# A change to a kernel

A Trainium2 kernel in raw Bass. Each change is traced through the code before it is run; then its result is given, and at the end why.

## The inputs

From the reference program:

~~~python
kernel_name = 'mk_gnn_ffn_d2_gnn_r32_0a91ad'
~~~

The reference program's inputs, by name, type and shape:

~~~text
x: float32 [3125, 256]
src: int32 [50000]
dst: int32 [50000]
edge_type_16: int32 [50000]
L0_gnn_W_self: float32 [3, 256, 256]
L0_gnn_W_neigh: float32 [3, 256, 256]
L0_gnn_bias: float32 [3, 256]
L0_ffn_gamma: float32 [256]
L0_ffn_beta: float32 [256]
L0_ffn_Wr: float32 [256, 8]
L0_ffn_br: float32 [8]
L0_ffn_W1: float32 [8, 256, 512]
L0_ffn_b1: float32 [8, 512]
L0_ffn_W2: float32 [8, 512, 256]
L0_ffn_b2: float32 [8, 256]
L1_gnn_relvectors: float32 [16, 256]
L1_gnn_w_ih: float32 [768, 256]
L1_gnn_w_hh: float32 [768, 256]
L1_gnn_b_ih: float32 [768]
L1_gnn_b_hh: float32 [768]
L1_ffn_gate_w: float32 [256, 16]
L1_ffn_gate_b: float32 [16]
L1_ffn_w1: float32 [16, 256, 512]
L1_ffn_b1: float32 [16, 512]
L1_ffn_w2: float32 [16, 512, 256]
L1_ffn_b2: float32 [16, 256]
L1_ffn_gamma: float32 [256]
L1_ffn_beta: float32 [256]
~~~

## The kernel

This version passes the check below. Parts that the changes do not touch are left out, as marked.

~~~python
from contextlib import ExitStack, contextmanager
import numpy as np
import concourse.bass as bass
from concourse import mybir
F32 = mybir.dt.float32
F16 = mybir.dt.float16
I32 = mybir.dt.int32
ALU = mybir.AluOpType
ACT = mybir.ActivationFunctionType
AX = mybir.AxisListType
P = 128
N_NODES = 3125
D = 256
KD = D // P
N_EDGES = 50000
N_REL = 16
NT = -(-N_NODES // P)
NP = NT * P
LAST = N_NODES - (NT - 1) * P
ET = -(-N_EDGES // P)
# ... lines 21 to 28 stand in the diff
LAYERS = 3
# ... lines 30 to 37 stand in the diff
    pass
class Plan:
    pass
def max_tiles(experts):
    return 2 * NP // P + experts
@contextmanager
def semaphores(nc, tag):
    held = []
    def sem(name):
        held.append(nc.alloc_semaphore(tag + name))
        return held[-1]
    yield sem
    nc.clear_and_free_semaphores(held)
    nc.all_engine_barrier()
def at_start(k):
    return isinstance(k, int) and k == 0
def tile_loop(engine, step):
    step(0, 0)
    step(0, 1)
    with engine.Fori(1, NT // 2) as k:
        step(k, 0)
        step(k, 1)
    step(NT // 2, 0)
def rows(t):
    return bass.ds(t * P, P)
def uses(b):
    return NT // 2 + (1 - b)
# ... lines 65 to 98 stand in the diff
        with nc.Block() as block:
            @block.sync
            def _(sp):
                sp.wait_ge(padded, 1)
                for a, n in enumerate(names):
                    sp.dma_start(raw[:, a, 0:FG, :], ins[n][0:FG * P * P].rearrange(
                        "(g p e) -> p g e", g=FG, p=P)).then_inc(loaded, 16)
                    sp.dma_start(raw[0:REST, a, FG, :], ins[n][FG * P * P:FULL_ET * P].rearrange(
                        "(p e) -> p e", e=P)).then_inc(loaded, 16)
                    sp.dma_start(raw[REST:REST + 1, a, FG, 0:EDGE_TAIL], ins[n][FULL_ET * P:N_EDGES].rearrange(
# ... lines 109 to 152 stand in the diff
                nc.vector.scalar_tensor_tensor(inside[:], ps_low[:], last_node[:, 0:1], key[:], ALU.is_le, ALU.mult)
                dve.drain()
                nc.vector.scalar_tensor_tensor(key[:], inside[:], -1000.0, number[:], ALU.mult, ALU.add)
                dve.drain()
                nc.vector.tensor_reduce(left[:], key[:], AX.X, ALU.min)
                dve.drain()
                nc.vector.tensor_scalar(col[:, 0:1], left[:], 1000.0, float(ET - 1), ALU.add, ALU.min)
                nc.vector.scalar_tensor_tensor(key[:], number[:], 1.0, inside[:], ALU.add, ALU.mult)
                dve.drain()
                nc.vector.tensor_reduce(after[:], key[:], AX.X, ALU.max)
                dve.drain()
                nc.vector.scalar_tensor_tensor(left[:], col[:, 0:1], -1.0, after[:], ALU.mult, ALU.add)
                dve.drain()
                nc.vector.tensor_scalar(left_i[:], left[:], -1.0, None, ALU.add)
                dve.drain()
                nc.vector.tensor_scalar(left_i[:], left_i[:], 1, None, ALU.arith_shift_right)
                dve.drain()
                nc.vector.tensor_scalar(col[:, 1:2], left_i[:], 1.0, 1.0, ALU.max, ALU.add).then_inc(counted, 1)
# ... lines 171 to 209 stand in the diff
                sp.wait_ge(zeroed, 1)
                sp.dma_start(dr.x0[0:N_NODES, :], ins["x"]).then_inc(filled, 16)
                sp.dma_start(dr.x0[N_NODES:NP, :], zeros[0:NP - N_NODES, :]).then_inc(filled, 16)
                with sp.Fori(0, dr.slots.shape[0] // P) as q:
                    sp.dma_start(dr.slots[rows(q), :], zeros[:]).then_inc(filled, 16)
                sp.wait_ge(filled, 16 * (2 + dr.slots.shape[0] // P))
# ... lines 216 to 239 stand in the diff
                nc.vector.reciprocal(degree[:], degree[:])
                dve.drain()
                nc.vector.tensor_tensor(cst.inv_deg[:], degree[:], some[:], ALU.mult)
# ... lines 243 to 280 stand in the diff
    nc.vector.bn_aggr(small[:, 6:8], small[:, 0:6])
    dve.drain()
    nc.vector.tensor_scalar(small[:, 8:9], small[:, 7:8], EPS, None, ALU.add).then_inc(var_ready, 1)
    dve.wait_ge(std_ready, count)
    nc.vector.reciprocal(small[:, 10:11], small[:, 9:10])
    dve.drain()
    return nc.vector.tensor_scalar(out, src, small[:, 6:7], small[:, 10:11], ALU.subtract, ALU.mult)
def project(nc, ins, cst, dr, layer, source, parts):
    norm = layer == 0
    with ExitStack() as ctx:
        tag = f"proj{layer}_"
        sb = lambda n, s, d=F32: ctx.enter_context(nc.sbuf_tensor(tag + n, s, d))
        sem = ctx.enter_context(semaphores(nc, tag))
# ... lines 294 to 301 left out
        ps_t = [ctx.enter_context(nc.psum_tensor(tag + f"ps_t{b}", [P, KD, P], F32)) for b in range(2)]
        ps_o = [ctx.enter_context(nc.psum_tensor(tag + f"ps_o{b}", [P, 2 * D], F32)) for b in range(2)]
# ... lines 304 to 307 left out
        turned, hT_ready, product = sem("turned"), sem("hT_ready"), sem("product")
        hi_ready, rest_ready, own_ready, lo_ready = sem("hi_ready"), sem("rest_ready"), sem("own_ready"), sem("lo_ready")
        with nc.Block() as block:
            @block.sync
            def _(sp):
# ... lines 313 to 316 left out
                def step(k, b):
                    t = k * 2 + b
                    if not at_start(k):
                        sp.wait_ge(normed if norm else turned, t - 1)
                    sp.dma_start(h[b][:], source[rows(t), :]).then_inc(h_loaded[b], 16)
                tile_loop(sp, step)
            @block.tensor
            def _(pe):
                pe.wait_ge(w_loaded, 16 * (2 * KD + 1))
                def step(k, b):
                    t = k * 2 + b
                    if norm:
                        pe.wait_ge(normed, t + 1)
                    else:
                        pe.wait_ge(h_loaded[b], (k + 1) * 16)
                    for c in range(KD):
                        last = nc.tensor.transpose(ps_t[b][:, c, :], hn[b][:, c * P:(c + 1) * P], cst.ident[:])
                    last.then_inc(turned, 1)
                    pe.wait_ge(hT_ready, t + 1)
                    if not at_start(k):
                        pe.wait_ge(own_ready, t - 1)
                    for c in range(KD):
                        last = nc.tensor.matmul(ps_o[b][:], hT[b][:, c, :], weights[:, c, :],
                                                start=c == 0, stop=c == KD - 1)
                    last.then_inc(product, 1)
                tile_loop(pe, step)
            @block.scalar
            def _(act):
                def step(k, b):
                    t = k * 2 + b
                    if norm:
                        act.wait_ge(var_ready, t + 1)
                        nc.scalar.activation(small[:, 9:10], small[:, 8:9], ACT.Sqrt).then_inc(std_ready, 1)
                    act.wait_ge(turned, t + 1)
                    nc.scalar.copy(hT[b][:], ps_t[b][:]).then_inc(hT_ready, 1)
                    act.wait_ge(product, t + 1)
                    nc.scalar.copy(parts[:, bass.ds(t, 1), 0:D].rearrange("p a d -> p (a d)"),
                                   ps_o[b][:, D:2 * D]).then_inc(hi_ready, 1)
                tile_loop(act, step)
            @block.vector
            def _(dve):
                def load_norm(k, b):
                    t = k * 2 + b
                    dve.wait_ge(h_loaded[b], (k + 1) * 16)
                    if not at_start(k):
                        dve.wait_ge(turned, t - 1)
                    normalize(nc, dve, hn[b][:], h[b][:], small, var_ready, std_ready, t + 1).then_inc(normed, 1)
                def step(k, b):
                    t = k * 2 + b
                    if norm:
                        load_norm(k, b)
                    dve.wait_ge(product, t + 1)
                    dve.wait_ge(hi_ready, t + 1)
                    if not at_start(k):
                        dve.wait_ge(lo_ready, t - 1)
                    nc.vector.tensor_tensor(rest[b][:], ps_o[b][:, D:2 * D],
                                            parts[:, bass.ds(t, 1), 0:D].rearrange("p a d -> p (a d)"),
                                            ALU.subtract).then_inc(rest_ready, 1)
                    if not at_start(k):
                        dve.wait_ge(stored[b], k * 16)
                    dve.wait_ge(w_loaded, 16 * (2 * KD + 1))
                    nc.vector.tensor_tensor(own[b][:], ps_o[b][:, 0:D], bias[:], ALU.add).then_inc(own_ready, 1)
# ... lines 379 to 381 left out
                def step(k, b):
                    t = k * 2 + b
                    pool.wait_ge(rest_ready, t + 1)
                    nc.gpsimd.tensor_tensor(parts[:, bass.ds(t, 1), D:2 * D].rearrange("p a d -> p (a d)"),
                                            rest[b][:], cst.lo_scale[:], ALU.mult).then_inc(lo_ready, 1)
                    pool.wait_ge(own_ready, t + 1)
                    pool.dma_start(dr.own[rows(t), :], own[b][:]).then_inc(stored[b], 16)
# ... lines 389 to 391 left out
def aggregate(nc, ins, cst, dr, tag, parts, target, relu=False, residual=None, relations=False):
    with ExitStack() as ctx:
        sb = lambda n, s, d=F32: ctx.enter_context(nc.sbuf_tensor(tag + n, s, d))
        sem = ctx.enter_context(semaphores(nc, tag))
        own = [sb(f"own{b}", [P, D]) for b in range(2)]
        before = [sb(f"before{b}", [P, D]) for b in range(2)] if residual is not None else None
        total = [sb(f"total{b}", [P, D]) for b in range(2)]
        out = [sb(f"out{b}", [P, D]) for b in range(2)]
        ps = [ctx.enter_context(nc.psum_tensor(tag + f"ps{b}", [P, 2 * D], F32)) for b in range(2)]
        loaded = [sem(f"loaded{b}") for b in range(2)]
        stored = [sem(f"stored{b}") for b in range(2)]
        summed, taken, ready, rel_ready = sem("summed"), sem("taken"), sem("ready"), sem("rel_ready")
        if relations:
# ... lines 405 to 407 left out
            ps_rel = [ctx.enter_context(nc.psum_tensor(tag + f"ps_rel{b}", [N_REL, BANK], F32)) for b in range(2)]
            v_loaded, rel_copied, rel_turned = sem("v_loaded"), sem("rel_copied"), sem("rel_turned")
        per_tile = 1 + (residual is not None)
        with nc.Block() as block:
            @block.sync
            def _(sp):
# ... lines 414 to 416 left out
                def step(k, b):
                    t = k * 2 + b
                    if not at_start(k):
                        sp.wait_ge(ready, t - 1)
                    sp.dma_start(own[b][:], dr.own[rows(t), :]).then_inc(loaded[b], 16)
                    if residual is not None:
                        sp.dma_start(before[b][:], residual[rows(t), :]).then_inc(loaded[b], 16)
                tile_loop(sp, step)
            @block.tensor
            def _(pe):
                if relations:
                    pe.wait_ge(v_loaded, 16)
                def step(k, b):
                    t = k * 2 + b
                    if relations:
                        pe.wait_ge(rel_copied, t + 1)
                        nc.tensor.transpose(ps_rel[b][:, 0:P], rel_in[b][:], cst.ident[:]).then_inc(rel_turned, 1)
                    if not at_start(k):
                        pe.wait_ge(taken, t - 1)
                    for s in range(NT):
                        last = nc.tensor.matmul(ps[b][:], cst.counts[:, bass.ds(t, 1), s, :].rearrange("p a n -> p (a n)"),
                                                parts[:, s, :], start=s == 0, stop=s == NT - 1 and not relations,
                                                skip_group_check=True)
                    if relations:
                        pe.wait_ge(rel_ready, t + 1)
                        last = nc.tensor.matmul(ps[b][:, 0:D], rel_T[b][:], vectors[:], start=False, stop=True,
                                                skip_group_check=True)
                    last.then_inc(summed, 1)
                tile_loop(pe, step)
            @block.scalar
            def _(act):
                def step(k, b):
                    t = k * 2 + b
                    if relations:
                        if not at_start(k):
                            act.wait_ge(rel_turned, t - 1)
                        nc.scalar.copy(rel_in[b][:], cst.rel_count[:, bass.ds(t, 1), 0:N_REL].rearrange(
                            "p a r -> p (a r)")).then_inc(rel_copied, 1)
                        act.wait_ge(rel_turned, t + 1)
                        if not at_start(k):
                            act.wait_ge(summed, t - 1)
                        nc.scalar.copy(rel_T[b][:], ps_rel[b][:, 0:P]).then_inc(rel_ready, 1)
# ... lines 459 to 461 left out
            def _(dve):
                def step(k, b):
                    t = k * 2 + b
                    dve.wait_ge(summed, t + 1)
                    if not at_start(k):
                        dve.wait_ge(stored[b], k * 16)
                    if relations:
                        nc.vector.tensor_copy(total[b][:], ps[b][:, 0:D])
                        dve.drain()
                        nc.vector.scalar_tensor_tensor(out[b][:], ps[b][:, D:2 * D], 1.0 / LO_SCALE, total[b][:],
                                                       ALU.mult, ALU.add).then_inc(taken, 1)
# ... lines 473 to 475 left out
                    nc.vector.scalar_tensor_tensor(total[b][:], ps[b][:, D:2 * D], 1.0 / LO_SCALE, total[b][:],
                                                   ALU.mult, ALU.add).then_inc(taken, 1)
                    dve.drain()
                    dve.wait_ge(loaded[b], (k + 1) * (16 * per_tile))
                    last = nc.vector.scalar_tensor_tensor(out[b][:], total[b][:], cst.inv_deg[:, bass.ds(t, 1)], own[b][:],
                                                          ALU.mult, ALU.add)
                    if relu:
                        dve.drain()
                        last = nc.vector.tensor_scalar(out[b][:], out[b][:], 0.0, None, ALU.max)
                    if residual is not None:
                        dve.drain()
                        last = nc.vector.tensor_tensor(out[b][:], out[b][:], before[b][:], ALU.add)
# ... lines 488 to 491 left out
                def step(k, b):
                    t = k * 2 + b
                    pool.wait_ge(taken if relations else ready, t + 1)
                    pool.dma_start(target[rows(t), :], out[b][:]).then_inc(stored[b], 16)
# ... lines 496 to 498 left out
def route(nc, cst, dr, tag, source, experts, router, router_bias, gamma, beta, tokens, plan):
    norms = 2 if gamma is not None else 1
    with ExitStack() as ctx:
        sb = lambda n, s, d=F32: ctx.enter_context(nc.sbuf_tensor(tag + n, s, d))
        sem = ctx.enter_context(semaphores(nc, tag))
        pb = lambda n, s: ctx.enter_context(nc.psum_tensor(tag + n, s, F32))
        E = experts
        weights = sb("router", [P, KD, E])
        bias = sb("bias", [P, E])
        scale, shift = (sb("gamma", [P, D]), sb("beta", [P, D])) if gamma is not None else (None, None)
# ... lines 509 to 518 left out
        key = sb("key", [P, NT, E])
# ... lines 520 to 523 left out
        upto = sb("upto", [P, E, NT])
        tiles = sb("tiles", [P, E])
        tiles_i = sb("tiles_i", [P, E], I32)
        ends = sb("ends", [P, E])
        ones = sb("ones_e", [P, E])
        base = sb("base", [P, E])
# ... lines 530 to 534 left out
        w_loaded, consts = sem("w_loaded"), sem("consts")
        loaded = [sem(f"loaded{b}") for b in range(2)]
        var_ready, std_ready, normed, kept = sem("var_ready"), sem("std_ready"), sem("normed"), sem("kept")
        turned, xT_ready, scored, logit_ready = sem("turned"), sem("xT_ready"), sem("scored"), sem("logit_ready")
# ... lines 539 to 542 left out
        with nc.Block() as block:
# ... lines 544 to 550 left out
                def step(k, b):
                    t = k * 2 + b
                    if not at_start(k):
                        sp.wait_ge(normed, t - 1)
                    sp.dma_start(x[b][:], source[rows(t), :]).then_inc(loaded[b], 16)
# ... lines 556 to 558 left out
                def step(k, b):
                    t = k * 2 + b
                    for n in range(norms):
                        act.wait_ge(var_ready, t * norms + n + 1)
                        nc.scalar.activation(small[:, 9:10], small[:, 8:9], ACT.Sqrt).then_inc(std_ready, 1)
                    act.wait_ge(turned, t + 1)
                    nc.scalar.copy(xT[b][:], ps_t[b][:]).then_inc(xT_ready, 1)
# ... lines 566 to 569 left out
            def _(pe):
                pe.wait_ge(w_loaded, 16 * n_w)
                def step(k, b):
                    t = k * 2 + b
                    pe.wait_ge(normed, t + 1)
                    for c in range(KD):
                        last = nc.tensor.transpose(ps_t[b][:, c, :], xn[b][:, c * P:(c + 1) * P], cst.ident[:])
                    last.then_inc(turned, 1)
                    pe.wait_ge(xT_ready, t + 1)
                    if not at_start(k):
                        pe.wait_ge(logit_ready, t - 1)
                    for c in range(KD):
                        last = nc.tensor.matmul(ps_l[b][:, 0:E], xT[b][:, c, :], weights[:, c, :],
                                                start=c == 0, stop=c == KD - 1)
                    last.then_inc(scored, 1)
# ... lines 585 to 678 left out
                def step(k, b):
                    t = k * 2 + b
                    pool.wait_ge(normed, t + 1)
                    nc.gpsimd.tensor_copy(tokens[:, bass.ds(t, 1), :].rearrange("p a d -> p (a d)"),
                                          xn[b][:]).then_inc(kept, 1)
# ... lines 684 to 691 left out
def run_experts(nc, cst, dr, tag, experts, w1, b1, w2, b2, function, plan):
    with ExitStack() as ctx:
        sb = lambda n, s, d=F32: ctx.enter_context(nc.sbuf_tensor(tag + n, s, d))
        sem = ctx.enter_context(semaphores(nc, tag))
        pb = lambda n, s: ctx.enter_context(nc.psum_tensor(tag + n, s, F32))
        E = experts
# ... lines 698 to 721 left out
        with nc.Block() as block:
# ... lines 723 to 753 left out
            def _(pe):
# ... lines 755 to 762 left out
                def step(e, k, b, start, end):
                    with pe.Fori(start, end) as q:
                        pe.wait_ge(w_loaded[b], k * 32 + 32)
                        pe.wait_ge(xT_ready, q + 1)
                        for c in range(KH):
                            for i in range(KD):
                                last = nc.tensor.matmul(ps_h[c][:, 0:P], up[b][:, i, c * P:(c + 1) * P], xT[:, i, :],
# ... lines 770 to 773 left out
                        for c in range(KH):
                            pe.wait_ge(hT_ready, q * KH + (c + 1))
                            last = nc.tensor.matmul(ps_y[:, 0:D], hT[:, c, :], down[b][:, c, :],
# ... lines 777 to 784 left out
                def step(e, k, b, start, end):
                    with act.Fori(start, end) as q:
                        for c in range(KH):
                            act.wait_ge(h_ready, q * KH + (c + 1))
                            nc.scalar.activation(hT[:, c, :], ps_h[c][:, 0:P], function,
                                                 bias=b1_col[:, bass.ds(e * KH + c, 1)]).then_inc(hT_ready, 1)
# ... lines 791 to 797 left out
                def step(e, k, b, start, end):
                    with dve.Fori(start, end) as q:
                        dve.wait_ge(x_turned, q + 2)
                        nc.vector.tensor_copy(xT[:], ps_x[:]).then_inc(xT_ready, 1)
                        dve.wait_ge(y_product, q + 1)
                        dve.wait_ge(y_free, q + 1)
                        nc.vector.tensor_tensor(y[:], ps_y[:, 0:D], b2_all[:, bass.ds(e, 1), :].rearrange(
                            "p a d -> p (a d)"), ALU.add).then_inc(y_ready, 1)
                expert_loop(dve, step)
def combine(nc, cst, dr, tag, plan, source, target, parts=None, normed_out=None, tokens=None, gamma=None, beta=None,
            output=None):
    final = output is not None
    with ExitStack() as ctx:
        sb = lambda n, s, d=F32: ctx.enter_context(nc.sbuf_tensor(tag + n, s, d))
        sem = ctx.enter_context(semaphores(nc, tag))
# ... lines 813 to 819 left out
        scale, shift = (sb("gamma", [P, D]), sb("beta", [P, D])) if final else (None, None)
        w_loaded = sem("w_loaded")
        loaded = [sem(f"loaded{b}") for b in range(2)]
# ... lines 823 to 827 left out
        with nc.Block() as block:
# ... lines 829 to 859 left out
            def _(pool):
                for t in range(NT):
# ... lines 862 to 864 left out
                    for c in range(2):
                        pool.indirect_dma_start(y[b][c][:], None, dr.slots,
                                                bass.IndirectOffsetOnAxis(ap=plan.slot[c][:, t:t + 1], axis=0)).then_inc(got[b], 16)
            @block.scalar
            def _(act):
                def step(k, b):
                    t = k * 2 + b
                    act.wait_ge(var_ready, t + 1)
                    nc.scalar.activation(small[:, 9:10], small[:, 8:9], ACT.Sqrt).then_inc(std_ready, 1)
                    if not final:
                        act.wait_ge(ready, t + 1)
                        nc.scalar.copy(parts[:, bass.ds(t, 1), 0:D].rearrange("p a d -> p (a d)"), hn[b][:]).then_inc(hi_ready, 1)
                        act.wait_ge(rest_ready, t + 1)
                        nc.scalar.activation(parts[:, bass.ds(t, 1), D:2 * D].rearrange("p a d -> p (a d)"), rest[b][:],
                                             ACT.Copy, scale=LO_SCALE).then_inc(lo_ready, 1)
                tile_loop(act, step)
            @block.vector
            def _(dve):
                if final:
                    dve.wait_ge(w_loaded, 32)
                def step(k, b):
# ... lines 886 to 889 left out
                    nc.vector.scalar_tensor_tensor(mixed[b][:], y[b][1][:], plan.weight[1][:, bass.ds(t, 1)], mixed[b][:],
                                                   ALU.mult, ALU.add).then_inc(taken, 1)
                    dve.drain()
                    dve.wait_ge(loaded[b], k * 16 + 16)
                    if not at_start(k):
                        dve.wait_ge(stored[b], k * (16 * stores))
                    if final:
# ... lines 897 to 905 left out
                        nc.vector.tensor_tensor(out[b][:], mixed[b][:], x[b][:], ALU.add).then_inc(ready, 1)
# ... lines 907 to 916 left out
def gru(nc, ins, cst, dr, sums, states, source, target):
    G = 3 * D
    with ExitStack() as ctx:
        sb = lambda n, s, d=F32: ctx.enter_context(nc.sbuf_tensor("gru_" + n, s, d))
        sem = ctx.enter_context(semaphores(nc, "gru_"))
# ... lines 922 to 927 left out
        before = [sb(f"before{b}", [P, D]) for b in range(2)]
# ... lines 929 to 939 left out
        loaded = [sem(f"loaded{b}") for b in range(2)]
        stored = [sem(f"stored{b}") for b in range(2)]
        turned, xT_ready, product = sem("turned"), sem("xT_ready"), sem("product")
# ... lines 943 to 945 left out
        with nc.Block() as block:
            @block.sync
            def _(sp):
# ... lines 949 to 952 left out
                def step(k, b):
                    t = k * 2 + b
                    if not at_start(k):
                        sp.wait_ge(ready, t - 1)
                    sp.dma_start(x[b][0][:], sums[rows(t), :]).then_inc(loaded[b], 16)
                    sp.dma_start(x[b][1][:], states[rows(t), :]).then_inc(loaded[b], 16)
                    sp.dma_start(before[b][:], source[rows(t), :]).then_inc(loaded[b], 16)
                tile_loop(sp, step)
            @block.tensor
            def _(pe):
                pe.wait_ge(w_loaded, 64)
                n = 0
                for i in range(2):
                    for g in range(GC):
                        if n >= 2:
                            pe.wait_ge(w_ready, n - 1)
                        for c in range(KD):
                            last = nc.tensor.transpose(ps_t[n % 2][:, 0, c, :], w_rows[:, i, g, c * P:(c + 1) * P], cst.ident[:])
                        last.then_inc(w_turned, 1)
                        n += 1
                pe.wait_ge(w_ready, 2 * GC)
                def step(k, b):
                    t = k * 2 + b
                    pe.wait_ge(loaded[b], k * 48 + 48)
                    for i in range(2):
                        for c in range(KD):
                            last = nc.tensor.transpose(ps_t[b][:, i, c, :], x[b][i][:, c * P:(c + 1) * P], cst.ident[:])
                    last.then_inc(turned, 1)
# ... lines 981 to 987 left out
                    for i in range(2):
                        for c in range(KD):
                            last = nc.tensor.matmul(ps_n[b][:, i, :], xT[b][:, i, c, :], wT[:, i, c, 2 * D:G],
                                                    start=c == 0, stop=c == KD - 1)
                    last.then_inc(product, 1)
                tile_loop(pe, step)
            @block.scalar
            def _(act):
                n = 0
                for i in range(2):
                    for g in range(GC):
                        act.wait_ge(w_turned, n + 1)
                        nc.scalar.copy(wT[:, i, :, g * P:(g + 1) * P], ps_t[n % 2][:, 0]).then_inc(w_ready, 1)
                        n += 1
                def step(k, b):
                    t = k * 2 + b
                    act.wait_ge(turned, t + 1)
                    nc.scalar.copy(xT[b][:], ps_t[b][:]).then_inc(xT_ready, 1)
                    act.wait_ge(pre_ready, t + 1)
                    nc.scalar.activation(gate[b][:], pre[b][:], ACT.Sigmoid).then_inc(gate_ready, 1)
                    act.wait_ge(cand_ready, t + 1)
                    nc.scalar.activation(new[b][:], cand[b][:], ACT.Tanh).then_inc(new_ready, 1)
                tile_loop(act, step)
            @block.vector
            def _(dve):
                dve.wait_ge(w_loaded, 64)
                nc.vector.tensor_tensor(both[:], bias[:, 0, 0:2 * D], bias[:, 1, 0:2 * D], ALU.add)
                dve.drain()
                def step(k, b):
                    t = k * 2 + b
                    dve.wait_ge(product, t + 1)
                    nc.vector.tensor_tensor(pre[b][:], ps_g[b][:], both[:], ALU.add).then_inc(pre_ready, 1)
                    nc.vector.tensor_tensor(hidden[b][:], ps_n[b][:, 1, :], bias[:, 1, 2 * D:G], ALU.add)
                    nc.vector.tensor_tensor(cand[b][:], ps_n[b][:, 0, :], bias[:, 0, 2 * D:G], ALU.add)
# ... lines 1022 to 1025 left out
                    nc.vector.tensor_tensor(cand[b][:], cand[b][:], hidden[b][:], ALU.add).then_inc(cand_ready, 1)
# ... lines 1027 to 1030 left out
                    nc.vector.tensor_tensor(cand[b][:], new[b][:], before[b][:], ALU.add)
# ... lines 1032 to 1034 left out
                    nc.vector.tensor_tensor(out[b][:], hidden[b][:], cand[b][:], ALU.add).then_inc(ready, 1)
# ... lines 1036 to 1038 left out
                def step(k, b):
                    t = k * 2 + b
                    pool.wait_ge(ready, t + 1)
                    pool.dma_start(target[rows(t), :], out[b][:]).then_inc(stored[b], 16)
# ... lines 1043 to 1045 left out
def four_blocks(nc, ins, out):
    scratch = lambda n, r, c=D: nc.dram_tensor(n, [r, c], F32, kind="Internal").ap()
    dr = Scratch()
    dr.x0, dr.x1, dr.x2, dr.x3 = (scratch(f"x{i}", NP) for i in range(4))
    dr.h1, dr.h2 = scratch("h1", NP), scratch("h2", NP)
    dr.own, dr.hn, dr.red = scratch("own", NP), scratch("hn", NP), scratch("red", NP)
    dr.slots = scratch("slots", (max_tiles(16) + 1) * P)
    with ExitStack() as ctx:
        sb = lambda n, s, d=F32: ctx.enter_context(nc.sbuf_tensor(n, s, d))
        cst = Resident()
        cst.ident, cst.ones, cst.before = sb("ident", [P, P]), sb("ones", [P, P]), sb("before", [P, P])
        cst.lo_scale = sb("lo_scale", [P, D])
        with ExitStack() as graph:
            gb = lambda n, s, d=F32: graph.enter_context(nc.sbuf_tensor(n, s, d))
            cst.counts = gb("counts", [P, NT, NT, P], F16)
            cst.rel_count = gb("rel_count", [P, NT, N_REL + 1])
            cst.inv_deg = gb("inv_deg", [P, NT])
# ... lines 1063 to 1070 stand in the diff
                sources, targets = (dr.x0, dr.h1, dr.h2), (dr.h1, dr.h2, dr.x1)
                for layer in range(LAYERS):
                    project(nc, ins, cst, dr, layer, sources[layer], parts)
                    last = layer == LAYERS - 1
                    aggregate(nc, ins, cst, dr, f"agg{layer}_", parts, targets[layer], relu=not last,
                              residual=dr.x0 if last else None)
            def plan_for(stack, tag, experts):
                pb = lambda n, s, d=F32: stack.enter_context(nc.sbuf_tensor(tag + n, s, d))
                plan = Plan()
                plan.weight = [pb(f"weight{c}", [P, NT]) for c in range(2)]
                plan.slot = [pb(f"slot{c}", [P, NT], I32) for c in range(2)]
                plan.starts, plan.ends = pb("starts", [1, experts], I32), pb("ends", [1, experts], I32)
                return plan
            E0 = ins["L0_ffn_Wr"].shape[1]
            with ExitStack() as mix:
# ... lines 1086 to 1091 left out
                with nc.sbuf_tensor("parts_rel", [P, NT, 2 * D], F16) as parts:
# ... lines 1093 to 1096 left out
        with ExitStack() as mix:
            plan = plan_for(mix, "mix1_", E1)
            tokens = mix.enter_context(nc.sbuf_tensor("tokens1", [P, NT, D], F32))
# ... lines 1100 to 1118 left out
~~~

## The check

Each version is built for the chip and then run in the instruction-level simulator with its race detector on. The run must end, and the outputs must be finite and agree with the reference within bounds. A version can fail by a data race, a semaphore race, a deadlock, NaN or inf, wrong values, a read of memory that it has not written, or a refusal by the build. The simulator fills memory that was never written with NaN and refuses most reads of bytes that still belong to an earlier tile.

## Change 1, to the kernel above

~~~diff
--- before.py
+++ after.py
@@ -21,8 +21,10 @@
 EG = 4
 FULL_ET = N_EDGES // P
 EDGE_TAIL = N_EDGES - FULL_ET * P
-TT = 32
-MID = NP // 2
+WIN = 32
+WT = P // WIN
+NW = NP // WIN
+ETP = ET + 5
 NOWHERE = 4000
 HID = 512
 KH = HID // P
@@ -30,8 +32,6 @@
 EPS = 1e-5
 LO_SCALE = 2048.0
 BANK = 512
-CHUNKS = BANK // P
-NBANKS = -(-NT // CHUNKS)
 class Scratch:
     pass
 class Resident:
@@ -65,34 +65,34 @@
 def index_edges(nc, ins, cst, dr):
     with ExitStack() as ctx:
         sb = lambda n, s, d=F32: ctx.enter_context(nc.sbuf_tensor(n, s, d))
-        sem = ctx.enter_context(semaphores(nc, "graph_"))
-        raw = sb("edges_raw", [P, 3, EG, P], I32)
-        val = sb("edges_val", [P, 3, EG, P])
+        sem = ctx.enter_context(semaphores(nc, "edge_"))
+        free = cst.counts[:].rearrange("p t s n -> p (t s n)").bitcast(I32)
+        words = EG * P
+        columns = lambda first, n: free[:, first * words:(first + n) * words].rearrange("p (a g e) -> p a g e", a=n, g=EG)
+        raw, part, val = columns(0, 3), columns(3, 4), columns(7, 4).bitcast(F32)
+        rel = sb("edges_rel", [P, EG * P])
+        rel_no = sb("rel_no", [P, N_REL])
         low = sb("dst_low", [P, EG])
         high = sb("dst_high", [P, EG])
-        diag = sb("range_diag", [P, 2, EG, P])
-        ones = sb("range_ones", [P, TT])
-        upto = sb("range_upto", [TT, TT])
-        number = sb("range_number", [TT, EG * P])
-        first_node = sb("first_node", [TT, 1])
-        last_node = sb("last_node", [TT, 1])
-        inside = sb("range_inside", [TT, EG * P])
-        key = sb("range_key", [TT, EG * P])
-        after = sb("range_after", [TT, 1])
-        left = sb("range_left", [TT, 1])
-        left_i = sb("range_left_i", [TT, 1], I32)
-        col = sb("range_col", [TT, 3])
-        ps_edges = ctx.enter_context(nc.psum_tensor("ps_edges", [P, 3, EG * P], F32))
-        ps_low = ctx.enter_context(nc.psum_tensor("ps_low", [TT, EG * P], F32))
-        ps_high = ctx.enter_context(nc.psum_tensor("ps_high", [TT, EG * P], F32))
-        ps_before = ctx.enter_context(nc.psum_tensor("ps_before", [TT, BANK], F32))
-        ps_tab = ctx.enter_context(nc.psum_tensor("ps_tab", [TT, BANK], F32))
-        padded, loaded, consts = sem("edge_padded"), sem("edge_loaded"), sem("edge_consts")
-        valued, ranged = sem("edge_valued"), sem("edge_ranged")
-        turned, copied = sem("edge_turned"), sem("edge_copied")
-        spread, counted = sem("edge_spread"), sem("edge_counted")
-        summed, tabled = sem("edge_summed"), sem("edge_tabled")
-        turned_tab = sem("edge_turned_tab")
+        diag = columns(11, 2).bitcast(F32)
+        number = sb("range_number", [P, EG * P])
+        first_node = sb("first_node", [P, 1])
+        last_node = sb("last_node", [P, 1])
+        inside = sb("range_inside", [P, EG * P])
+        key = sb("range_key", [P, EG * P])
+        after = sb("range_after", [P, 1])
+        left = sb("range_left", [P, 1])
+        left_i = sb("range_left_i", [P, 1], I32)
+        col = sb("range_col", [P, 3])
+        ps_edges = ctx.enter_context(nc.psum_tensor("ps_edges", [P, 4, EG * P], F32))
+        ps_low = ctx.enter_context(nc.psum_tensor("ps_low", [P, EG * P], F32))
+        ps_high = ctx.enter_context(nc.psum_tensor("ps_high", [P, EG * P], F32))
+        ps_before = ctx.enter_context(nc.psum_tensor("ps_before", [P, BANK], F32))
+        ps_tab = ctx.enter_context(nc.psum_tensor("ps_tab", [P, BANK], F32))
+        padded, loaded, consts = sem("padded"), sem("loaded"), sem("consts")
+        valued, ranged = sem("valued"), sem("ranged")
+        turned, spread, counted = sem("turned"), sem("spread"), sem("counted")
+        summed, tabled, turned_tab = sem("summed"), sem("tabled"), sem("turned_tab")
         names = ("src", "dst", "edge_type_16")
         FG = FULL_ET // P
         REST = FULL_ET - FG * P
@@ -109,44 +109,55 @@
                         "(p e) -> p e", p=1)).then_inc(loaded, 16)
             @block.gpsimd
             def _(pool):
+                iota = lambda out, pattern, base, step: nc.gpsimd.iota(
+                    out, pattern, base=base, channel_multiplier=step, allow_small_or_imprecise_dtypes=True)
                 nc.gpsimd.memset(raw[:, :, FG, :], NOWHERE).then_inc(padded, 1)
-                nc.gpsimd.memset(ones[:], 1.0)
-                nc.gpsimd.memset(upto[:], 1.0)
                 nc.gpsimd.memset(cst.ident[:], 0.0)
                 nc.gpsimd.memset(cst.ones[:], 1.0)
                 nc.gpsimd.memset(cst.before[:], 1.0)
                 nc.gpsimd.memset(cst.lo_scale[:], LO_SCALE)
-                nc.gpsimd.iota(cst.node_of[:], [[1, NP]], base=-MID, channel_multiplier=0,
-                               allow_small_or_imprecise_dtypes=True)
-                nc.gpsimd.iota(number[:], [[1, EG * P]], base=0, channel_multiplier=0,
-                               allow_small_or_imprecise_dtypes=True)
-                nc.gpsimd.iota(first_node[:], [[0, 1]], base=-MID, channel_multiplier=P,
-                               allow_small_or_imprecise_dtypes=True)
-                nc.gpsimd.iota(last_node[:], [[0, 1]], base=P - 1 - MID, channel_multiplier=P,
-                               allow_small_or_imprecise_dtypes=True)
+                nc.gpsimd.memset(cst.win_node[:], -2.0 * NOWHERE)
                 pool.drain()
                 nc.gpsimd.affine_select(out=cst.ident[:], in_=cst.ident[:], compare_op=ALU.not_equal, fill=1.0,
                                         base=0, pattern=[[-1, P]], channel_multiplier=1)
                 nc.gpsimd.affine_select(out=cst.before[:], in_=cst.before[:], compare_op=ALU.is_gt, fill=0.0,
                                         base=0, pattern=[[1, P]], channel_multiplier=-1)
-                nc.gpsimd.affine_select(out=upto[:], in_=upto[:], compare_op=ALU.is_gt, fill=0.0,
-                                        base=0, pattern=[[1, TT]], channel_multiplier=-1).then_inc(consts, 1)
+                iota(cst.place_no[:], [[1, NT * WIN]], 0, 0)
+                iota(cst.win_lo[:], [[P, NW]], 0, 0)
+                iota(cst.tile_node[:], [[P, NT]], 0, 0)
+                for q in range(WT):
+                    iota(cst.win_node[:, q, q * WIN:(q + 1) * WIN], [[1, WIN]], q * WIN, 0)
+                iota(rel_no[:], [[1, N_REL]], 0, 0)
+                iota(number[:], [[1, EG * P]], 0, 0)
+                iota(first_node[:], [[0, 1]], 0, WIN)
+                iota(last_node[:], [[0, 1]], WIN - 1, WIN).then_inc(consts, 1)
             @block.vector
             def _(dve):
+                nc.vector.memset(cst.is_rel[:], 1.0)
                 dve.wait_ge(loaded, 16 * 9)
-                nc.vector.tensor_scalar(val[:, 0:2], raw[:, 0:2], -float(MID), None, ALU.add)
-                nc.vector.tensor_copy(val[:, 2], raw[:, 2]).then_inc(valued, 1)
-                dve.drain()
-                nc.vector.tensor_reduce(low[:], val[:, 1], AX.X, ALU.min)
-                nc.vector.tensor_reduce(high[:], val[:, 1], AX.X, ALU.max)
+                bits, wbits = P.bit_length() - 1, WIN.bit_length() - 1
+                shift = (ALU.logical_shift_right, ALU.logical_shift_left)
+                nc.vector.tensor_copy(val[:, 2], raw[:, 1])
+                nc.vector.tensor_scalar(part[:, 0], raw[:, 0], P - 1, None, ALU.bitwise_and)
+                nc.vector.tensor_scalar(part[:, 1], raw[:, 1], wbits, bits, *shift)
+                nc.vector.tensor_scalar(part[:, 2], raw[:, 0], bits, wbits, *shift)
+                nc.vector.tensor_scalar(part[:, 3], raw[:, 1], WIN - 1, None, ALU.bitwise_and)
+                nc.vector.tensor_copy(val[:, 3], raw[:, 2])
+                nc.vector.tensor_tensor(val[:, 0], part[:, 0], part[:, 1], ALU.add)
+                nc.vector.tensor_tensor(val[:, 1], part[:, 2], part[:, 3], ALU.add).then_inc(valued, 1)
+                nc.vector.tensor_reduce(low[:], val[:, 2], AX.X, ALU.min)
+                nc.vector.tensor_reduce(high[:], val[:, 2], AX.X, ALU.max)
+                dve.drain()
                 dve.wait_ge(consts, 1)
-                dve.drain()
                 for side, v in enumerate((low, high)):
                     for g in range(EG):
                         last = nc.vector.tensor_scalar(diag[:, side, g, :], cst.ident[:], v[:, g:g + 1], None, ALU.mult)
                 last.then_inc(ranged, 1)
                 dve.wait_ge(turned, 1)
-                nc.vector.tensor_copy(cst.edge[:], ps_edges[:]).then_inc(copied, 1)
+                nc.vector.tensor_copy(rel[:], ps_edges[:, 3])
+                nc.vector.tensor_copy(cst.edge[:], ps_edges[:, 0:3])
+                nc.vector.tensor_tensor(cst.is_rel[:, :, 0:N_REL], rel[:, 0:ETP].unsqueeze(2).to_broadcast([P, ETP, N_REL]),
+                                        rel_no[:].unsqueeze(1).to_broadcast([P, ETP, N_REL]), ALU.is_equal)
                 dve.wait_ge(spread, 1)
                 nc.vector.tensor_scalar(key[:], ps_high[:], first_node[:, 0:1], None, ALU.is_ge)
                 dve.drain()
@@ -171,39 +182,55 @@
                 dve.wait_ge(summed, 1)
                 nc.vector.tensor_copy(col[:, 2:3], ps_before[:, 0:1]).then_inc(tabled, 1)
                 dve.wait_ge(turned_tab, 1)
-                nc.vector.tensor_copy(cst.ranges[:], ps_tab[0:3, 0:TT])
+                nc.vector.tensor_copy(cst.ranges[:], ps_tab[0:3, 0:P])
             @block.tensor
             def _(pe):
                 pe.wait_ge(consts, 1)
                 pe.wait_ge(valued, 1)
-                for a in range(3):
+                for a in range(4):
                     for g in range(EG):
                         last = nc.tensor.transpose(ps_edges[:, a, g * P:(g + 1) * P], val[:, a, g, :], cst.ident[:])
                 last.then_inc(turned, 1)
                 pe.wait_ge(ranged, 1)
                 for side, ps in enumerate((ps_low, ps_high)):
                     for g in range(EG):
-                        last = nc.tensor.matmul(ps[:, g * P:(g + 1) * P], ones[:], diag[:, side, g, :],
+                        last = nc.tensor.matmul(ps[:, g * P:(g + 1) * P], cst.ones[:], diag[:, side, g, :],
                                                 start=True, stop=True)
                 last.then_inc(spread, 1)
                 pe.wait_ge(counted, 1)
-                nc.tensor.matmul(ps_before[:, 0:1], upto[:], col[:, 1:2], start=True, stop=True).then_inc(summed, 1)
+                nc.tensor.matmul(ps_before[:, 0:1], cst.before[:], col[:, 1:2], start=True, stop=True).then_inc(summed, 1)
                 pe.wait_ge(tabled, 1)
-                nc.tensor.transpose(ps_tab[0:3, 0:TT], col[:], cst.ident[0:TT, 0:TT]).then_inc(turned_tab, 1)
+                nc.tensor.transpose(ps_tab[0:3, 0:P], col[:], cst.ident[:]).then_inc(turned_tab, 1)
 def build_counts(nc, ins, cst, dr):
     with ExitStack() as ctx:
         sb = lambda n, s, d=F32: ctx.enter_context(nc.sbuf_tensor(n, s, d))
         sem = ctx.enter_context(semaphores(nc, "graph_"))
-        is_src = [sb(f"is_src{h}", [P, NP], F16) for h in range(2)]
-        is_dst = [sb(f"is_dst{h}", [P, P], F16) for h in range(2)]
-        is_rel = [sb(f"is_rel{h}", [P, N_REL + 1], F16) for h in range(2)]
+        PLACES = NT * WIN
+        is_place = [sb(f"is_place{h}", [P, PLACES], F16) for h in range(2)]
+        is_lo = [sb(f"is_lo{h}", [P, P], F16) for h in range(2)]
+        is_node = [sb(f"is_node{h}", [P, P], F16) for h in range(2)]
         zeros = sb("zeros", [P, D])
         degree = sb("degree", [P, NT])
         some = sb("degree_some", [P, NT])
-        acc = ctx.enter_context(nc.psum_tensor("ps_counts", [P, NBANKS * BANK], F32))
-        acc_rel = ctx.enter_context(nc.psum_tensor("ps_rel", [P, BANK], F32))
-        hot, spent, moved = sem("hot"), sem("hot_spent"), sem("counts_moved")
+        acc = [[ctx.enter_context(nc.psum_tensor(f"ps_counts{b}_{i}", [P, BANK], F32)) for i in range(2)] for b in range(2)]
+        acc_rel = [ctx.enter_context(nc.psum_tensor(f"ps_rel{b}", [P, BANK], F32)) for b in range(2)]
+        SPLIT = ((0, BANK), (BANK, PLACES))
+        MOVES = len(SPLIT)
+        hot, spent, moved, rel_moved = sem("hot"), sem("spent"), sem("moved"), sem("rel_moved")
         zeroed, filled = sem("zeroed"), sem("filled")
+        def window(engine, t, q):
+            w = bass.ds(t * WT + q, 1)
+            return (engine.value_load(cst.ranges[0:1, w], min_val=0, max_val=ET - 1),
+                    engine.value_load(cst.ranges[1:2, w], min_val=2, max_val=ET),
+                    engine.value_load(cst.ranges[2:3, w], min_val=0, max_val=NW * ET))
+        def node_tiles(engine, step):
+            with engine.Fori(0, NT // 2) as k:
+                step(k * 2, 0)
+                step(k * 2 + 1, 1)
+            step(NT - 1, 0)
+        def edge_no(first, n, h):
+            return nc.s_assert_within(first + n * 2 + h, 0, ETP - 1,
+                                      skip_runtime_bounds_check_because="edge tiles end below")
         with nc.Block() as block:
             @block.sync
             def _(sp):
@@ -216,24 +243,22 @@
             @block.vector
             def _(dve):
                 nc.vector.memset(zeros[:], 0.0).then_inc(zeroed, 1)
-                for h in range(2):
-                    nc.vector.memset(is_rel[h][:, N_REL:], 1.0)
-                with dve.Fori(0, NT) as t:
-                    first = dve.value_load(cst.ranges[0:1, bass.ds(t, 1)], min_val=0, max_val=ET - 1)
-                    pairs = dve.value_load(cst.ranges[1:2, bass.ds(t, 1)], min_val=2, max_val=ET)
-                    done = dve.value_load(cst.ranges[2:3, bass.ds(t, 1)], min_val=0, max_val=NT * ET)
-                    with dve.Fori(0, pairs) as n:
-                        for h in range(2):
-                            j = nc.s_assert_within(first + n * 2 + h, 0, EG * P - 1,
-                                                   skip_runtime_bounds_check_because="edge tiles end below")
-                            dve.wait_ge(spent, (done + n) * 2 + h + 1)
-                            nc.vector.tensor_scalar(is_src[h][:], cst.node_of[:], cst.edge[:, 0, bass.ds(j, 1)],
-                                                    None, ALU.is_equal)
-                            nc.vector.tensor_scalar(is_dst[h][:], cst.node_of[:, bass.ds(t * P, P)],
-                                                    cst.edge[:, 1, bass.ds(j, 1)], None, ALU.is_equal)
-                            nc.vector.tensor_scalar(is_rel[h][:, 0:N_REL], cst.node_of[:, MID:MID + N_REL],
-                                                    cst.edge[:, 2, bass.ds(j, 1)], None, ALU.is_equal).then_inc(hot, 1)
-                dve.wait_ge(moved, (NBANKS + 1) * (NT + 1))
+                def step(t, b):
+                    for q in range(WT):
+                        first, pairs, done = window(dve, t, q)
+                        w = bass.ds(t * WT + q, 1)
+                        with dve.Fori(0, pairs) as n:
+                            for h in range(2):
+                                j = bass.ds(edge_no(first, n, h), 1)
+                                dve.wait_ge(spent, (done + n) * 2 + h + 1)
+                                nc.vector.tensor_scalar(is_place[h][:], cst.place_no[:], cst.edge[:, 1, j],
+                                                        None, ALU.is_equal)
+                                nc.vector.tensor_scalar(is_lo[h][:], cst.place_no[:, 0:P], cst.win_lo[:, w],
+                                                        cst.edge[:, 0, j], ALU.add, ALU.is_equal)
+                                nc.vector.tensor_scalar(is_node[h][:], cst.win_node[:, q, :], cst.tile_node[:, bass.ds(t, 1)],
+                                                        cst.edge[:, 2, j], ALU.add, ALU.is_equal).then_inc(hot, 1)
+                node_tiles(dve, step)
+                dve.wait_ge(rel_moved, NT + 2)
                 nc.vector.tensor_scalar(degree[:], cst.rel_count[:, :, N_REL], 1.0, None, ALU.max)
                 nc.vector.tensor_scalar(some[:], cst.rel_count[:, :, N_REL], 1.0, None, ALU.min)
                 dve.drain()
@@ -243,38 +268,40 @@
             @block.tensor
             def _(pe):
                 pe.sem_inc(spent, 2)
-                def edge_tile(t, done, n, h, first):
+                def edge_tile(q, b, first, done, n, h, start):
                     pe.wait_ge(hot, (done + n) * 2 + h + 1)
-                    for c in range(NT):
-                        if first and c % CHUNKS == 0:
-                            pe.wait_ge(moved, t * (NBANKS + 1) + (c // CHUNKS + 1))
-                        nc.tensor.matmul(acc[:, c * P:(c + 1) * P], is_src[h][:, c * P:(c + 1) * P], is_dst[h][:],
-                                         start=first and c % CHUNKS == 0, stop=True, skip_group_check=True)
-                    if first:
-                        pe.wait_ge(moved, (t + 1) * (NBANKS + 1))
-                    nc.tensor.matmul(acc_rel[:, 0:N_REL + 1], is_dst[h][:], is_rel[h][:], start=first, stop=True,
-                                     skip_group_check=True).then_inc(spent, 1)
-                with pe.Fori(0, NT) as t:
-                    pairs = pe.value_load(cst.ranges[1:2, bass.ds(t, 1)], min_val=2, max_val=ET)
-                    done = pe.value_load(cst.ranges[2:3, bass.ds(t, 1)], min_val=0, max_val=NT * ET)
-                    edge_tile(t, done, 0, 0, True)
-                    edge_tile(t, done, 0, 1, False)
-                    with pe.Fori(1, pairs) as n:
-                        edge_tile(t, done, n, 0, False)
-                        edge_tile(t, done, n, 1, False)
+                    for i, (lo, hi) in enumerate(SPLIT):
+                        nc.tensor.matmul(acc[q % 2][i][:, 0:hi - lo], is_lo[h][:], is_place[h][:, lo:hi],
+                                         start=start, stop=True, skip_group_check=True)
+                    nc.tensor.matmul(acc_rel[b][:, 0:N_REL + 1], is_node[h][:],
+                                     cst.is_rel[:, bass.ds(edge_no(first, n, h), 1), :].rearrange("p a r -> p (a r)"),
+                                     start=start and q == 0, stop=True, skip_group_check=True).then_inc(spent, 1)
+                def step(t, b):
+                    pe.wait_ge(rel_moved, t + 1)
+                    for q in range(WT):
+                        first, pairs, done = window(pe, t, q)
+                        pe.wait_ge(moved, (t * WT + q) * MOVES + MOVES)
+                        edge_tile(q, b, first, done, 0, 0, True)
+                        edge_tile(q, b, first, done, 0, 1, False)
+                        with pe.Fori(1, pairs) as n:
+                            edge_tile(q, b, first, done, n, 0, False)
+                            edge_tile(q, b, first, done, n, 1, False)
+                node_tiles(pe, step)
             @block.scalar
             def _(act):
-                act.sem_inc(moved, NBANKS + 1)
-                with act.Fori(0, NT) as t:
-                    pairs = act.value_load(cst.ranges[1:2, bass.ds(t, 1)], min_val=2, max_val=ET)
-                    done = act.value_load(cst.ranges[2:3, bass.ds(t, 1)], min_val=0, max_val=NT * ET)
-                    act.wait_ge(spent, (done + pairs) * 2 + 2)
-                    row = cst.counts[:, bass.ds(t, 1), :, :].rearrange("p a s n -> p (a s n)")
-                    for b in range(NBANKS):
-                        lo, hi = b * BANK, min((b + 1) * BANK, NP)
-                        nc.scalar.copy(row[:, lo:hi], acc[:, lo:hi]).then_inc(moved, 1)
+                act.sem_inc(moved, MOVES * 2)
+                act.sem_inc(rel_moved, 2)
+                def step(t, b):
+                    for q in range(WT):
+                        first, pairs, done = window(act, t, q)
+                        act.wait_ge(spent, (done + pairs) * 2 + 2)
+                        at = slice(q * WIN, (q + 1) * WIN)
+                        for i, (lo, hi) in enumerate(SPLIT):
+                            nc.scalar.copy(cst.counts[:, bass.ds(t, 1), lo // WIN:hi // WIN, at].rearrange("p a s n -> p (a s) n"),
+                                           acc[q % 2][i][:, 0:hi - lo].rearrange("p (s n) -> p s n", n=WIN)).then_inc(moved, 1)
                     nc.scalar.copy(cst.rel_count[:, bass.ds(t, 1), :].rearrange("p a r -> p (a r)"),
-                                   acc_rel[:, 0:N_REL + 1]).then_inc(moved, 1)
+                                   acc_rel[b][:, 0:N_REL + 1]).then_inc(rel_moved, 1)
+                node_tiles(act, step)
 def normalize(nc, dve, out, src, small, var_ready, std_ready, count):
     nc.vector.bn_stats(small[:, 0:6], src)
     dve.drain()
@@ -1063,8 +1090,12 @@
             with ExitStack() as edges:
                 eb = lambda n, s, d=F32: edges.enter_context(nc.sbuf_tensor(n, s, d))
                 cst.edge = eb("edge", [P, 3, EG * P])
-                cst.node_of = eb("node_of", [P, NP], F16)
-                cst.ranges = eb("ranges", [3, TT], I32)
+                cst.is_rel = eb("is_rel", [P, ETP, N_REL + 1], F16)
+                cst.place_no = eb("place_no", [P, NT * WIN], F16)
+                cst.win_lo = eb("win_lo", [P, NW])
+                cst.tile_node = eb("tile_node", [P, NT])
+                cst.win_node = eb("win_node", [P, WT, P], F16)
+                cst.ranges = eb("ranges", [3, P], I32)
                 index_edges(nc, ins, cst, dr)
                 build_counts(nc, ins, cst, dr)
             with nc.sbuf_tensor("parts", [P, NT, 2 * D], F16) as parts:
~~~

### Trace

1. Hunks in order.
   - Constants: WIN=32, WT=4, NW=100, ETP=391+5=396; TT, MID, CHUNKS and NBANKS go.
   - `index_edges` buffers: `raw`, `part`, `val`, `diag` become views of `cst.counts`; `rel` and `rel_no` are new; ranges use 128 partitions; `ps_edges` gets 4 planes.
   - Pool: new iotas. `number`, `first_node` and `last_node` move behind the drain, and `consts` moves to the last iota.
   - Vector: edge fields built by masks and shifts, drains rearranged, `cst.is_rel` built.
   - Tensor: `cst.ones` and `cst.before` replace `ones` and `upto`.
   - `build_counts`: windows of 32 destinations, `acc[2][2]`, `acc_rel[2]`, semaphores `hot`, `spent`, `moved`, `rel_moved`.
   - `four_blocks`: new tensors in the `edges` stack.

2. Views and space. `cst.counts` holds 25*25*128 = 80000 halves, so 40000 words. The views end at (11+2)*512 = 6656 words and do not overlap. Resident bytes per partition are about 187.6 KB, and `index_edges` adds about 8.3 KB. The total of about 196 KB is below the usable space of about 208 KiB. PSUM: `ps_edges` takes 4 banks and four more tensors take 4, which makes 8. `build_counts` uses 4+2 = 6 banks. Space closes.

3. Encoding. Field 0 is (src&127) + (dst>>5)*128, field 1 is (src>>7)*32 + (dst&31), and field 2 is dst. For src 3124, field 1 is at most 24*32+31 = 799, the last value of `place_no`. Padding 4000 gives field 1 = 992, field 0 = 16032 and dst 4000, and none of them matches. The -8000 in `win_node` is a multiple of 4, so F16 holds it exactly, and adding t*128 stays negative. F16 place numbers up to 799 are exact. The values agree with the layout `counts[src low, t, s, n]`.

4. Ranges. Can a window run past `is_rel`? An empty window gives first = min(1000, 390) = 390, after = 0, left = -390, then max(-196, 1)+1 = 2 pairs, so tiles 390 to 393. A window ending at 390 with an odd count reaches at most 391, and a single tile at 390 reaches 393. All are under 395. Windows 100 to 127 also get numbers, but they follow window 99 in the exclusive prefix and are never loaded. `cst.before` keeps i>p, the same relation as the removed `upto`.

5. `spent` and `hot`. PE starts `spent` at 2. The first DVE waits are 1 and 2; at n=1, h=0 it waits for 3, after the first edge tile released buffer 0. PE waits `hot` for (done+n)*2+h+1, which is exactly that tile's increment. In a window with done=30 and pairs=3, ACT waits for 68 = 2+66, so all 66 edge tiles are finished. Closed.

6. `moved` and `rel_moved`. ACT starts them at 4 and 2. For window W, PE waits for 2W+2: window 0 needs 2, window 1 needs 4, and window 2 needs 6, which the two copies of window 0 provide. Window 99 needs 200 = 4+2*98. Tile t waits `rel_moved` for t+1; tile 24 needs 25 = 2+23, so tile 22 has left `acc_rel[0]`. DVE finally waits for 27 = 2+25. `acc_rel` starts only at q=0, h=0 of the first pair. PE and ACT stay in different banks.

7. Output copy. ACT writes `lo // WIN:hi // WIN`, so s 0 to 16 and 16 to 25, at n q*32 to q*32+32, from 512 and 288 columns. The shapes agree, and all of `counts` is rewritten after its use as scratch. Merging `(a s)` has a of size one, like `parts[:, bass.ds(t, 1), 0:D]`, where the outer stride also does not equal the inner extent.

8. Pool. `cst.ident`, `cst.before` and `cst.win_node` are memset, then drained, then selected or partly overwritten. The other iotas write fresh buffers. `consts` sits on the last iota; does it cover the earlier ones? Their instructions precede it, and each core works through its shares in order, so its completion on every core covers them.

9. DVE setup. The writes are, in order: `val[:, 2]`, `part[:, 0]`, `part[:, 1]`, `part[:, 2]`, `part[:, 3]`, `val[:, 3]`. Then `tensor_tensor(val[:, 0], part[:, 0], part[:, 1], ALU.add)` and `tensor_tensor(val[:, 1], part[:, 2], part[:, 3], ALU.add)` read what this engine wrote. Is there a drain or a wait on the producers between? There is neither: `dve.wait_ge(loaded, 16 * 9)` stands before all of them and covers none of them. The read of `part[:, 3]` follows its write with two instructions between.

10. Next, `tensor_reduce(low[:], val[:, 2], AX.X, ALU.min)` follows. The old code had `dve.drain()` between the `valued` increment and the reductions; the new one has its only drain after both reductions. That drain orders `low` and `high` for `diag`, but not `val[:, 2]` for the reductions. `valued` is awaited by PE alone.

11. After `turned`: `tensor_copy(rel[:], ps_edges[:, 3])`, `tensor_copy(cst.edge[:], ps_edges[:, 0:3])`, then the `tensor_tensor` into `cst.is_rel` reads `rel`. Again there is no drain and no wait, with only one instruction between. The VectorE page of the Trainium skill says the pipeline flush does not make a same-engine read-after-write safe. It also says that one intervening DVE instruction removed the stale read as measured, so the numbers may well come out right. That observation is not an ordering edge that a race detector can see. Elsewhere the kernel drains even at such a distance: `degree` is written, `some` is written, then a drain precedes the reciprocal of `degree`.

12. Remaining operands. Mask and shift work on I32 in and out with integer immediates. The adds read small integers and write F32 exactly. Two pointer scalars, `win_lo` and `edge`, are both F32. The `is_rel` memset is separated from its overwrite by a drain. `ranges` is fully written from a 3x128 transpose. The many `value_load` calls, 36 per engine, may press on registers, but no printed line gives a limit.

13. Weighing. Counts, windows, banks and semaphores close. What stays open are three same-engine dependencies with nothing ordering them: `part` to the adds, `val[:, 2]` to the reductions, and `rel` to `is_rel`. They stand in straight code and occur on every run. The likely result is a reported race at the first add; should the detector accept in-order distance, the version would pass.

Verdict before the run: it fails with a data race (chance of passing: 35 in 100).

### Result

The version failed with a data race.

~~~text
RaceCondition: Single-core race (core 0)
READ(counts) without proper synchronization with prior op WRITE(counts) which is DVE instruction #3, but this READ is only synchronized with DVE instructions through #0.
Prior Instruction I-91 : DVE TensorScalarPtr out=[dt.int32@counts_set+1536:[[40000, 128], [1, 512]]] in=[dt.int32@counts_set:[[40000, 128], [1, 512]], 127] op0=AluOpType.bitwise_and reverse0=False op1=AluOpType.bypass reverse1=False apply_transpose=False is_tensor_scalar_addr=False is_scalar_tensor_tensor=False is_tensor_tensor_scan=False negate_second_output=False 
Current Instruction I-96 : DVE TensorTensor out=[dt.float32@counts_set+3584:[[40000, 128], [1, 512]]] in=[dt.int32@counts_set+1536:[[40000, 128], [1, 512]], dt.int32@counts_set+2048:[[40000, 128], [1, 512]]] op=AluOpType.add 
~~~

## Trying a fix

Step 9 found this: write I-91, DVE #3, fills `part[:, 0]` at offset 1536, and read I-96 takes it in the first add, synchronized only through #0. A drain before the adds also covers step 10's `val[:, 2]`; step 11's `rel` needs its own.

~~~diff
--- before.py
+++ after.py
@@ -144,4 +144,5 @@
                 nc.vector.tensor_scalar(part[:, 3], raw[:, 1], WIN - 1, None, ALU.bitwise_and)
                 nc.vector.tensor_copy(val[:, 3], raw[:, 2])
+                dve.drain()
                 nc.vector.tensor_tensor(val[:, 0], part[:, 0], part[:, 1], ALU.add)
                 nc.vector.tensor_tensor(val[:, 1], part[:, 2], part[:, 3], ALU.add).then_inc(valued, 1)
@@ -157,4 +158,5 @@
                 nc.vector.tensor_copy(rel[:], ps_edges[:, 3])
                 nc.vector.tensor_copy(cst.edge[:], ps_edges[:, 0:3])
+                dve.drain()
                 nc.vector.tensor_tensor(cst.is_rel[:, :, 0:N_REL], rel[:, 0:ETP].unsqueeze(2).to_broadcast([P, ETP, N_REL]),
                                         rel_no[:].unsqueeze(1).to_broadcast([P, ETP, N_REL]), ALU.is_equal)
~~~

The first drain stands after all writes of `part` and `val[:, 2]` and before the adds and reductions; the second orders `rel` before the `is_rel` comparison. Neither touches a semaphore count or takes space, so no deadlock arises from them. The run stopped early, so `build_counts` is untested: its window loops, its runtime bounds and its strided copy into `cst.counts` could hide another fault. Their counts close on paper, which favours a pass. Chance of passing: 85 in 100.

The patched version passed the check.

The pass confirms the two drains together and shows that `build_counts`, which the forecast left open, holds in the simulator; it does not prove the second drain alone, and the patched version was not run on a chip. The patch cures the fault by real ordering. It gives up only the overlap of Vector instructions across the two drains and no part of the change.

## Why change 1 failed

The deciding rule comes from the message: a same-engine read needs synchronization with its writer, and queue order does not count. Before the change, the `dve.drain()` after `valued` stood between the writes of `val` and the reductions; `part` and `rel` did not exist.

For a chip, the VectorE page of the Trainium skill says the pipeline flush alone does not make such a read safe, but that one intervening Vector instruction removed the staleness measured. Here four stand between the write of `part[:, 0]` and its read, and one for `rel`. By that measurement stale data is unlikely here, but it is an observation and not an ordering: the same page says that AWS's compiler, too, treats such a read as needing a semaphore. This code was not run on a chip.

The trace in hindsight. The verdict before the run was right. Step 9 decided it, and step 13 placed the report at the first add, where it came. The result settles step 13's doubt whether the detector accepts in-order distance: four intervening instructions were not enough. The pairs of steps 10 and 11, `val[:, 2]` to the reductions and `rel` to `is_rel`, were not reached by the message; in the patched version the first added drain covers the former and the second covers the latter. The pass of the patched version also closes, for the build and simulator, step 12's register doubt over 36 `value_load` calls per engine.

To carry over. When a change splits one Vector computation into several that feed each other through SBUF, or moves a drain, list each same-engine write and its first read and look for a drain or wait between them. Intervening instructions do not satisfy this race detector, even where the VectorE page measured that one removed the stale read.
